# A change to a kernel

A Trainium2 kernel in Tile for eight cores. Each change is traced through the code before it is run; then its result is given, and at the end why.

## The inputs

From the reference program:

~~~python
kernel_name = 'mk_recurrent_d1_jaxref_r4_894da2'
_drawn_inputs = setup_float32
def setup_float32(seed: int=0):
    np.random.seed(seed)
    _w = jnp.asarray
    def _L0_attn_setup():
        import jax, jax.numpy as jnp
        import numpy as np
        HIDDEN = 512
        KEY = 512
        EPS = 1e-05
        key = jax.random.key(0)
        k1, k2, k3 = jax.random.split(key, 3)
        B, S = (4, 512)
        x = jax.random.normal(k1, (B, S, HIDDEN), dtype=jnp.float32)
        bq = 1.0 / np.sqrt(HIDDEN)
        qkv = jax.random.uniform(k2, (HIDDEN, KEY * 3), minval=-bq, maxval=bq, dtype=jnp.float32)
        bo = 1.0 / np.sqrt(KEY)
        o_proj = jax.random.uniform(k3, (KEY, HIDDEN), minval=-bo, maxval=bo, dtype=jnp.float32)
        gamma = jnp.ones((HIDDEN,), dtype=jnp.float32)
        beta = jnp.zeros((HIDDEN,), dtype=jnp.float32)
        return {'x': x, 'qkv': qkv, 'o_proj': o_proj, 'gamma': gamma, 'beta': beta}
    _L0_attn_in = _L0_attn_setup()
    def _L0_ffn_setup():
        import jax, jax.numpy as jnp
        import numpy as np
        from jax import lax
        E = 8
        K = 2
        D = 512
        H = 352
        NS = 2
        B, T = (2, 512)
        EPS = 1e-20
        HS = H * NS
        def _silu(v):
            return v * jax.nn.sigmoid(v)
        key = jax.random.key(0)
        ks = jax.random.split(key, 8)
        s = 0.02
        return {'x': jax.random.normal(ks[0], (B, T, D), jnp.float32), 'router_w': jax.random.normal(ks[1], (E, D), jnp.float32) * 0.006, 'wg': jax.random.normal(ks[2], (E, D, H), jnp.float32) * s, 'wu': jax.random.normal(ks[3], (E, D, H), jnp.float32) * s, 'wd': jax.random.normal(ks[4], (E, H, D), jnp.float32) * s, 'sg': jax.random.normal(ks[5], (D, HS), jnp.float32) * s, 'su': jax.random.normal(ks[6], (D, HS), jnp.float32) * s, 'sd': jax.random.normal(ks[7], (HS, D), jnp.float32) * s}
    _L0_ffn_in = _L0_ffn_setup()
    _d = {'L0_attn_x': _L0_attn_in['x'], 'L0_attn_qkv': _L0_attn_in['qkv'], 'L0_attn_o_proj': _L0_attn_in['o_proj'], 'L0_attn_gamma': _L0_attn_in['gamma'], 'L0_attn_beta': _L0_attn_in['beta'], 'L0_ffn_router_w': _L0_ffn_in['router_w'], 'L0_ffn_wg': _L0_ffn_in['wg'], 'L0_ffn_wu': _L0_ffn_in['wu'], 'L0_ffn_wd': _L0_ffn_in['wd'], 'L0_ffn_sg': _L0_ffn_in['sg'], 'L0_ffn_su': _L0_ffn_in['su'], 'L0_ffn_sd': _L0_ffn_in['sd']}
    _x0 = _d['L0_attn_x']
    _d['L0_attn_x'] = jax.random.normal(jax.random.fold_in(jax.random.key(0), 1), (4, 1024, 512), dtype=_x0.dtype)
    del _x0
    return _d
def setup_float32(seed=0):
    import zlib
    import numpy as np
    out = dict(_drawn_inputs(seed))
    spreads = {'L0_attn_gamma': (1.0, 0.6), 'L0_attn_beta': (0.0, 0.8)}
    factors = {'L0_attn_qkv': 8.0,
     'L0_attn_o_proj': 8.0,
     'L0_ffn_router_w': 4.543,
     'L0_ffn_wg': 3.986,
     'L0_ffn_wu': 3.902,
     'L0_ffn_wd': 3.905}
    for name, (base, spread) in spreads.items():
        noise = np.random.default_rng([zlib.crc32(name.encode()), seed]).standard_normal(out[name].shape)
        drawn = base * np.exp(spread * noise) if base else spread * noise
        out[name] = jnp.asarray(drawn.astype(out[name].dtype))
    for name, factor in factors.items():
        out[name] = (out[name] * factor).astype(out[name].dtype)
    return out
def setup_inputs():
    return {k: jnp.asarray(v).astype(jnp.bfloat16) for k, v in setup_float32(0).items()}
~~~

## The kernel

This version passes the check below. Parts that the changes do not touch are left out, as marked.

~~~python
import numpy as np
import concourse.bass as bass
import concourse.tile as tile
from concourse import mybir
from concourse.libnrt import (
    PhysicalAddress,
    get_dma_mask_from_physical,
    logical_to_physical_core_id,
)
from concourse.masks import make_identity
BF = mybir.dt.bfloat16
FH = mybir.dt.float16
F32 = mybir.dt.float32
I32 = mybir.dt.int32
U32 = mybir.dt.uint32
ALU = mybir.AluOpType
ACT = mybir.ActivationFunctionType
AX = mybir.AxisListType.X
PSUM = bass.MemoryType.PSUM
P = 128
D = 512
KT = 4
E = 8
H = 352
HS = 704
NJ = 4
EPS = 1e-5
NEG = -1e30
SCALE = 1.0 / float(np.sqrt(512.0))
HT = [(0, 128), (128, 128), (256, 96)]
C = 176
NS = C * E
BIG = 65536.0
DX = D + E
CR = C - 64
EL = E - 2
NY = EL * C
ST = [(i * 128, min(128, HS - i * 128)) for i in range(6)]
WB = 5
def input_shard_spec():
    return {"L0_attn_x": (("core_a", "core_b"), None, None)}
def kernel(tc, ins, outs):
# ... lines 43 to 52 left out
    sel_tab = nc.inline_tensor(
        np.stack([np.tile(np.float32([[SCALE, 0.0, 1.0, 0.0]]), (P, 1)), np.tile(np.float32([[0.0, 1.0, 0.0, 1.0]]), (P, 1))])
# ... lines 55 to 58 left out
    xd = nc.dram_tensor("xn_rows", [NJ * P, DX], FH)
    yd = nc.dram_tensor("yd_slots", [NY + 1, D], BF)
    with (
        tc.sbuf_pool(name="const", bufs=1) as cp,
        tc.sbuf_pool(name="work", bufs=2) as wp,
        tc.tile_pool(name="ps1", bufs=8, space=PSUM) as ps1,
        tc.manual_schedule(engines={mybir.EngineType.PE, mybir.EngineType.Activation, mybir.EngineType.DVE}),
    ):
        def bank(shape, dt=F32):
            return ps1.tile(shape, dt, name="bank", tag="mm")
        fins = [cp.tile([P, D], BF, name=f"fin{j}") for j in range(NJ)]
        sg = cp.tile([P, KT, HS], BF, name="sg", tag="L0")
        su = cp.tile([P, KT, HS], BF, name="su", tag="L1")
        sd = cp.tile([P, 6, D], BF, name="sd", tag="L2")
        hS = cp.tile([P, 6, NJ * P], BF, name="hS", tag="L3")
        with tc.manual_schedule():
            wz = cp.tile([P, D], BF, name="wz")
            dve.memset(wz[:], 1.0)
            zt = cp.tile([P, DX], FH, name="zt")
            dve.memset(zt[:], 0.0)
            rw_sb = cp.tile([E, D], BF, name="rw_sb")
            act.dma_start(out=rw_sb[:], in_=ins["L0_ffn_router_w"][:, :])
            gam = cp.tile([P, KT], BF, name="gam")
            bet = cp.tile([P, KT], BF, name="bet")
            sel = cp.tile([P, 4], F32, name="sel")
            hsel = cp.tile([P, 1], F32, name="hsel")
            xv = x[0].rearrange("(j h p) d -> h p j d", j=NJ, h=2, p=P)
            x_own = [cp.tile([P, D], BF, name=f"x_own{j}") for j in range(NJ)]
            x_oth = cp.tile([P, NJ, D], BF, name="x_oth")
            wl = cp.tile([P, KT, D], BF, name="wl", tag="d4")
            wks = cp.tile([P, D], BF, name="wks")
            wos = cp.tile([P, KT, P], BF, name="wos")
            SA = 3 * P
            def load_shared(dst, name, c0, c1):
                sp.dma_start(out=dst[:, :, c0:c1], in_=ins[name][:, c0:c1].rearrange("(k p) h -> p k h", p=P))
# ... lines 94 to 112 left out
            for e in range(E):
                wg.append(cp.tile([P, KT, H], BF, name="wg_", tag="wg", bufs=WB))
                wu.append(cp.tile([P, KT, H], BF, name="wu_", tag="wu", bufs=WB))
                wd.append(cp.tile([P, 3, D], BF, name="wd_", tag="wd", bufs=WB))
            def load_expert(e):
                d = sp.dma_start(out=wg[e][:], in_=ins["L0_ffn_wg"][e].rearrange("(k p) h -> p k h", p=P))
                if e == 1:
                    tc.add_manual_dep(d.ins, rows0.ins.name, mybir.DependencyInfo(mybir.DependencyClass.Sync, mybir.DependencyReason.DATA),
                                      reason="rows first")
                sp.dma_start(out=wu[e][:], in_=ins["L0_ffn_wu"][e].rearrange("(k p) h -> p k h", p=P))
                sp.dma_start(out=wd[e][:, 0:2, :], in_=ins["L0_ffn_wd"][e, 0:256, :].rearrange("(k p) h -> p k h", p=P))
                sp.dma_start(out=wd[e][0:96, 2, :], in_=ins["L0_ffn_wd"][e, 256:352, :])
            idb = cp.tile([P, P], BF, name="idb")
            make_identity(nc, idb[:])
            idh = cp.tile([P, P], FH, name="idh")
            dve.tensor_copy(idh[:], idb[:])
            mhalf = cp.tile([P, NJ], F32, name="mhalf")
            pool.memset(mhalf[:], -0.5)
            ones = cp.tile([P, P], BF, name="ones")
            pool.memset(ones[:], 1.0)
            ioe_i = cp.tile([P, E], I32, name="ioe_i")
            pool.iota(ioe_i[:], pattern=[[1, E]], base=0, channel_multiplier=0)
            rid_i = cp.tile([P, NJ], I32, name="rid_i")
            pool.iota(rid_i[:], pattern=[[P, NJ]], base=1, channel_multiplier=1)
            tri = cp.tile([P, P], BF, name="tri")
# ... lines 138 to 140 left out
            xs = cp.tile([P, NJ, DX], FH, name="xs")
            rid = cp.tile([P, NJ], FH, name="rid")
            pool.tensor_copy(rid[:], rid_i[:])
            iot_i = cp.tile([P, D], I32, name="iot_i", tag="a4")
            pool.iota(iot_i[:], pattern=[[1, D]], base=0, channel_multiplier=0)
            iot = cp.tile([P, D], FH, name="iot")
            pool.tensor_copy(iot[:], iot_i[:])
            ioe = cp.tile([P, E], F32, name="ioe")
            ioc = cp.tile([P, E], F32, name="ioc")
            dve.tensor_copy(ioe[:], ioe_i[:])
            dve.tensor_scalar(out=ioc[:], in0=ioe[:], scalar1=float(C), scalar2=None, op0=ALU.mult)
            def transp(dst, src, ident, dt, eng):
                pt = bank([P, KT, P], dt)
                for k in range(KT):
                    pe.transpose(pt[:, k, :], src[:, k * P : (k + 1) * P], ident)
                if eng == "v":
                    dve.tensor_copy(dst, pt[:])
                else:
                    act.copy(dst, pt[:])
            def spin(n):
                pz = bank([P, D])
                for i in range(n):
                    pe.matmul(pz[:], lhsT=wz[:, 0:P], rhs=wz[:], start=True, stop=True)
            xn = xs[:, :, 0:D]
            gates = xs[:, :, D : D + E]
            rwT = cp.tile([P, KT, E], BF, name="rwT")
# ... lines 167 to 171 left out
            xrT = cp.tile([P, KT, NJ * P], BF, name="xrT", tag="a4")
            for j in range(NJ):
                transp(xrT[:, :, j * P : (j + 1) * P], x_own[j], idb[:], BF, "s")
            spin(4)
            plg = bank([P, NJ + 1, E])
            for k in range(KT):
                pe.matmul(plg[:, NJ, :], lhsT=ones[:], rhs=rwT[:, k, :], start=(k == 0), stop=(k == KT - 1))
# ... lines 179 to 182 left out
            sumw = cp.tile([P, E], F32, name="sumw")
            act.copy(sumw[:], plg[:, NJ, :])
            mv = cp.tile([P, 2, NJ, 2], F32, name="mv")
            ve = cp.tile([P, NJ], F32, name="ve")
            r1 = cp.tile([P, NJ], F32, name="r1")
            ve2 = cp.tile([P, 2, NJ], F32, name="ve2")
            rr = cp.tile([P, 2, NJ], F32, name="rr")
            nb = cp.tile([P, 2, NJ], F32, name="nb")
            def stats(w, j, src):
                st = wp.tile([P, 6], F32, name="st", bufs=4)
                dve.bn_stats(st[:], src)
                dve.bn_aggr(mv[:, w, j, :], st[:])
            def norm1(h):
                s2 = slice(2 * h, 2 * h + 2)
                dve.tensor_scalar(out=ve[:, s2], in0=mv[:, 0, s2, 1], scalar1=EPS, scalar2=None, op0=ALU.add)
                pool.tensor_tensor(out=r1[:, s2], in0=ve[:, s2], in1=mhalf[:, 0:2], op=ALU.pow)
            def xnorm(j):
                dve.tensor_scalar(out=xn[:, j, :], in0=x_own[j][:], scalar1=mv[:, 0, j, 0:1], scalar2=r1[:, j : j + 1],
                                  op0=ALU.subtract, op1=ALU.mult)
            def norm2(w):
                pool.tensor_scalar(out=ve2[:, w], in0=mv[:, w, :, 1], scalar1=1.0 + EPS, scalar2=EPS * EPS, op0=ALU.mult, op1=ALU.add)
                pool.tensor_tensor(out=rr[:, w], in0=ve2[:, w], in1=mhalf[:], op=ALU.pow)
            stats(0, 0, x_own[0][:])
            stats(0, 1, x_own[1][:])
            norm1(0)
            stats(0, 2, x_own[2][:])
            xnorm(0)
            xnorm(1)
            stats(0, 3, x_own[3][:])
            norm1(1)
            norm2(0)
            xnT = cp.tile([P, KT, NJ * P], FH, name="xnT", tag="b4")
            def xn_t(j):
                transp(xnT[:, :, j * P : (j + 1) * P], xn[:, j, :], idh[:], FH, "s")
            wlT = cp.tile([P, KT, D], BF, name="wlT", tag="c4")
            def wl_t(t):
                transp(wlT[:, :, t * P : (t + 1) * P], wl[:, t, :], idb[:], BF, "s")
# ... lines 220 to 222 left out
            SH = [P, NJ, E]
            lg = cp.tile(SH, F32, name="lg")
            lg2 = cp.tile(SH, F32, name="lg2")
            nmr = cp.tile([P, NJ], F32, name="nmr")
            xnorm(2)
            xnorm(3)
            dve.scalar_tensor_tensor(out=nmr[:], in0=mv[:, 0, :, 0], scalar=-1.0, in1=r1[:], op0=ALU.mult, op1=ALU.mult)
            dve.tensor_tensor(out=lg[:], in0=plg[:, 0:NJ, :], in1=r1[:].unsqueeze(2).broadcast_to(SH), op=ALU.mult)
            dve.tensor_tensor(out=lg2[:], in0=sumw[:].unsqueeze(1).broadcast_to(SH), in1=nmr[:].unsqueeze(2).broadcast_to(SH), op=ALU.mult)
            dve.tensor_tensor(out=lg[:], in0=lg[:], in1=lg2[:], op=ALU.add)
            top = cp.tile([P, NJ, 8], F32, name="top")
            idx = cp.tile([P, NJ, 8], U32, name="idx")
# ... lines 235 to 238 left out
            ev = cp.tile(SH, F32, name="ev")
            ex = cp.tile(SH, F32, name="ex")
            dve.tensor_tensor(out=ev[:], in0=lg[:], in1=top[:, :, 0:1].broadcast_to(SH), op=ALU.subtract)
            idf = cp.tile([P, 2, NJ], F32, name="idf")
            dve.tensor_copy(idf[:].rearrange("p s j -> p j s"), idx[:, :, 0:2])
            oh = cp.tile([P, 2, NJ, E], F32, name="oh")
# ... lines 245 to 248 left out
            mm_ = cp.tile(SH, BF, name="mm_")
            dve.tensor_tensor(out=mm_[:], in0=oh[:, 0], in1=oh[:, 1], op=ALU.add)
            def up_half(w, i, g=None, c=None):
                o, n = ST[i]
                g = bank([P, D]) if g is None else g
                c = c or slice(0, D)
                for k in range(KT):
                    pe.matmul(g[0:n, c], lhsT=w[:, k, o : o + n], rhs=xnT[:, k, c], start=(k == 0), stop=(k == KT - 1))
                return g
            def up_act(i, g):
                n = ST[i][1]
                sl = wp.tile([P, D], BF, name="sl")
                act.activation(sl[0:n, :], g[0:n, :], ACT.Silu)
                return sl
            def up_mul(i, sl, u):
                n = ST[i][1]
                dve.tensor_tensor(out=hS[0:n, i, :], in0=sl[0:n, :], in1=u[0:n, :], op=ALU.mult)
            def shared_up(i):
                g = up_half(sg, i)
                sl = up_act(i, g)
                up_mul(i, sl, up_half(su, i))
# ... lines 270 to 278 left out
            sl0 = up_act(0, g0)
            prk = bank([P, NJ, E])
            pe.matmul(prk[:], lhsT=tri[:], rhs=mm_[:], start=True, stop=False)
            for j in range(NJ - 1):
# ... lines 283 to 289 left out
            sgu = cp.tile([P, KT, P], BF, name="sgu")
            ssum = cp.tile([P, NJ], F32, name="ssum")
            den = cp.tile([P, NJ], F32, name="den")
            ovf = cp.tile(SH, F32, name="ovf")
            sf = cp.tile([P, 2, NJ], F32, name="sf")
            slotg = cp.tile([P, 2, NJ], I32, name="slotg")
            exm = cp.tile(SH, F32, name="exm")
            dve.tensor_tensor(out=exm[:], in0=ex[:], in1=mm_[:], op=ALU.mult)
            dve.tensor_reduce(out=ssum[:], in_=ex[:], axis=AX, op=ALU.add)
            rk = cp.tile(SH, F32, name="rk")
            dve.scalar_tensor_tensor(out=rk[:], in0=prk[:], scalar=1.0, in1=mm_[:], op0=ALU.add, op1=ALU.mult)
            dve.tensor_scalar(out=ovf[:], in0=prk[:], scalar1=float(C), scalar2=BIG, op0=ALU.is_ge, op1=ALU.mult)
            dve.tensor_scalar(out=rk[:], in0=rk[:], scalar1=-1.0, scalar2=None, op0=ALU.add)
            dve.tensor_reduce(out=den[:], in_=exm[:], axis=AX, op=ALU.add)
            dve.tensor_tensor(out=ovf[:], in0=ovf[:], in1=prk[:], op=ALU.add)
            dve.scalar_tensor_tensor(out=den[:], in0=ssum[:], scalar=1e-20, in1=den[:], op0=ALU.mult, op1=ALU.add)
            dve.tensor_tensor(out=ovf[:], in0=ovf[:], in1=ioc[:].unsqueeze(1).broadcast_to(SH), op=ALU.add)
            dve.reciprocal(den[:], den[:])
            for s in range(2):
                dve.tensor_tensor(out=oh[:, s], in0=oh[:, s], in1=ovf[:], op=ALU.mult)
            dve.scalar_tensor_tensor(out=gates, in0=exm[:], scalar=0.5, in1=den[:].unsqueeze(2).broadcast_to(SH),
                                     op0=ALU.mult, op1=ALU.mult)
            dve.tensor_reduce(out=sf[:], in_=oh[:], axis=AX, op=ALU.add)
            dve.tensor_scalar(out=slotg[:], in0=sf[:], scalar1=float(NY), scalar2=None, op0=ALU.min)
            pcn = bank([P, E])
            cmx = cp.tile([P, 1], F32, name="cmx")
            flag = cp.tile([P, 1], I32, name="flag")
            for j in range(NJ):
                pe.matmul(pcn[:], lhsT=ones[:], rhs=mm_[:, j, :], start=(j == 0), stop=(j == NJ - 1))
            sp.dma_start(out=xd.ap().rearrange("(j p) d -> p j d", p=P), in_=xs[:])
            load_expert(0)
            oneh = [cp.tile([P, E // 2, NJ, C], FH, name="oneh", tag="xhT")]
            pidx = bank([P, E + E // 2])
            ident = cp.tile([P, E + E // 2], F32, name="ident")
            idxs = cp.tile([P, E + E // 2], I32, name="idxs")
            xm = [cp.tile([P, DX], FH, name=f"xm{e}") for e in range(E)]
            xr = [cp.tile([P, DX], FH, name=f"xr{q}") for q in range(E // 2)]
            def onehot(e):
                for j in range(NJ):
                    dve.tensor_scalar(out=oneh[e // 4][:, e % 4, j, :], in0=iot[:, 0:C], scalar1=rk[:, j, e : e + 1], scalar2=None, op0=ALU.is_equal)
            def slot_rows(q):
                for e in (2 * q, 2 * q + 1):
                    for j in range(NJ):
                        pe.matmul(pidx[:, e : e + 1], lhsT=oneh[e // 4][:, e % 4, j, 0:P], rhs=rid[:, j : j + 1], start=(j == 0), stop=(j == NJ - 1))
                for b in range(2):
                    h = slice(64 * b, 64 * b + 64)
                    for j in range(NJ):
                        pe.matmul(pidx[h, E + q : E + q + 1], lhsT=oneh[q // 2][:, 2 * (q % 2) + b, j, CR:C], rhs=rid[:, j : j + 1],
                                  start=(j == 0), stop=(j == NJ - 1))
            def slot_index(q0, q1):
                for c in (slice(2 * q0, 2 * q1), slice(E + q0, E + q1)):
                    dve.tensor_scalar(out=ident[:, c], in0=pidx[:, c], scalar1=-1.0, scalar2=None, op0=ALU.add)
                    dve.tensor_scalar(out=idxs[:, c], in0=ident[:, c], scalar1=0.0, scalar2=None, op0=ALU.max)
            last_load = [None]
            def load_xe(q):
                for dst, c in ((xm[2 * q], 2 * q), (xm[2 * q + 1], 2 * q + 1), (xr[q], E + q)):
                    last_load[0] = pool.indirect_dma_start(
                        out=dst[:], out_offset=None, in_=xd.ap(),
                        in_offset=bass.IndirectOffsetOnAxis(ap=idxs[:, c : c + 1], axis=0),
                        bounds_check=NJ * P - 1)
            onehot(0)
# ... lines 351 to 355 left out
            dve.tensor_reduce(out=cmx[:], in_=pcn[:], axis=AX, op=ALU.max)
            dve.tensor_scalar(out=flag[:], in0=cmx[:], scalar1=float(C), scalar2=None, op0=ALU.is_gt)
            mask = cp.tile([P, 2 * P], BF, name="mask")
            pool.memset(mask[:], 0.0)
            pool.affine_select(out=mask[:, 0:P], in_=mask[:, 0:P], compare_op=ALU.is_ge, fill=NEG,
                               base=0, pattern=[[-1, P]], channel_multiplier=1)
            keep = cp.tile([P, 2], F32, name="keep")
            pool.memset(keep[:], 1.0)
            pool.memset(keep[0:16, 1:2], 0.0)
            pool.memset(keep[64:80, 1:2], 0.0)
            def xhat(w, j):
                if w == 0 or j % 2 == 0:
                    src = x_own[j][:] if w == 0 else x_oth[:, j, :]
                    act.activation(xh[:, 2 * j + w, :], src, ACT.Identity, scale=rr[:, w, j : j + 1], bias=nb[:, w, j : j + 1])
                else:
                    pool.tensor_scalar(out=xh[:, 2 * j + 1, :], in0=x_oth[:, j, :], scalar1=mv[:, 1, j, 0:1], scalar2=rr[:, 1, j : j + 1],
                                       op0=ALU.subtract, op1=ALU.mult)
            dve.scalar_tensor_tensor(out=nb[:, 0], in0=mv[:, 0, :, 0], scalar=-1.0, in1=rr[:, 0], op0=ALU.mult, op1=ALU.mult)
            dve.tensor_copy(sgu[:, :, 0:64], sg[:, :, 640:704])
            dve.tensor_copy(sgu[:, :, 64:128], su[:, :, 640:704])
            gamf = cp.tile([P, KT], F32, name="gamf")
            betf = cp.tile([P, KT], F32, name="betf")
            fac = cp.tile([P, KT], F32, name="fac")
            mrg = cp.tile([P, KT, P], BF, name="mrg")
            mine = cp.tile([P, KT + 1, P], FH, name="mine")
            wvo = cp.tile([P, KT, P], FH, name="wvo")
            brep = cp.tile([P, KT, P], FH, name="brep")
            every = cp.tile([P, 8, KT + 1, P], FH, name="every")
            wl_t(1)
            wl_t(2)
            shared_up(2)
            slot_rows(0)
            slot_rows(1)
            slot_index(0, 2)
            load_xe(0)
            rows0 = last_load[0]
            load_xe(1)
            wl_t(3)
            shared_up(3)
            pk = bank([P, KT, P], BF)
            for k in range(KT):
                pe.transpose(pk[:, k, :], wks[:, k * P : (k + 1) * P], idb[:])
            dve.tensor_scalar(out=mrg[:], in0=wos[:], scalar1=sel[:, 3:4], scalar2=None, op0=ALU.mult)
            dve.scalar_tensor_tensor(out=mrg[:], in0=pk[:], scalar=sel[:, 2:3], in1=mrg[:], op0=ALU.mult, op1=ALU.add)
            shared_up(4)
            xh = cp.tile([P, 2 * NJ, D], FH, name="xh", tag="xh")
            xhat(0, 0)
            g5 = bank([P, D])
            for k in range(KT):
                pe.matmul(g5[:], lhsT=sgu[:, k, :], rhs=xnT[:, k, :], start=(k == 0), stop=(k == KT - 1))
            sl5 = wp.tile([P, D], BF, name="sl")
            act.activation(sl5[64:128, :], g5[0:64, :], ACT.Silu)
            dve.tensor_tensor(out=hS[64:128, 5, :], in0=sl5[64:128, :], in1=g5[64:128, :], op=ALU.mult)
            pm = bank([P, KT, P])
            for t in range(KT):
                for k in range(KT):
                    pe.matmul(pm[:, t, :], lhsT=wlT[:, k, t * P : (t + 1) * P], rhs=mrg[:, k, :], start=(k == 0), stop=(k == KT - 1))
            dve.tensor_copy(gamf[:], gam[:])
            dve.tensor_copy(betf[:], bet[:])
            dve.tensor_scalar(out=fac[:], in0=gamf[:], scalar1=sel[:, 1:2], scalar2=sel[:, 0:1], op0=ALU.mult, op1=ALU.add)
            dve.tensor_copy(brep[:], betf[:].unsqueeze(2).broadcast_to([P, KT, P]))
            dve.tensor_copy(wvo[:], pm[:])
            dve.tensor_tensor(out=mine[:, 0:KT], in0=pm[:], in1=fac[:].unsqueeze(2).broadcast_to([P, KT, P]), op=ALU.mult)
            for j in range(NJ):
                stats(1, j, x_oth[:, j, :])
            norm2(1)
            dve.scalar_tensor_tensor(out=nb[:, 1], in0=mv[:, 1, :, 0], scalar=-1.0, in1=rr[:, 1], op0=ALU.mult, op1=ALU.mult)
            dve.tensor_scalar(out=mask[:, P:], in0=mask[:, P:], scalar1=hsel[:], scalar2=None, op0=ALU.add)
            acc = cp.tile([P, NJ, D], BF, name="acc")
            def shared_down(j):
                py = bank([P, D])
                for i, (_, n) in enumerate(ST):
                    o = P - n
                    pe.matmul(py[:], lhsT=hS[o:P, i, j * P : (j + 1) * P], rhs=sd[o:P, i, :],
                              start=(i == 0), stop=(i == len(ST) - 1))
                act.activation(acc[:, j, :], py[:], ACT.Copy, scale=0.5)
            shared_down(0)
            xhat(0, 1)
            pb = bank([P, P])
            for k in range(KT):
                pe.matmul(pb[:], lhsT=brep[:, k, :], rhs=wvo[:, k, :], start=(k == 0), stop=(k == KT - 1))
            dve.tensor_copy(mine[:, KT, :], pb[:])
            shared_down(1)
            xhat(0, 2)
            xhat(0, 3)
            oneh.append(cp.tile([P, E // 2, NJ, C], FH, name="oneh", tag="xhT"))
            for e in range(4, E):
                onehot(e)
            shared_down(2)
            slot_rows(2)
            slot_rows(3)
            slot_index(2, 4)
            load_xe(2)
            load_xe(3)
            xhat(1, 0)
            shared_down(3)
            for j in range(1, NJ):
                xhat(1, j)
        fw = cp.tile([P, KT, HS], BF, name="fw", tag="L0")
        fd = cp.tile([P, 6, D], BF, name="fd", tag="L2")
        fh = cp.tile([P, 6, D], BF, name="fh", tag="L3")
        ctr = cp.tile([P, 1], F32, name="ctr")
        gse = cp.tile([P, NJ, E], F32, name="gse")
        gcol = cp.tile([P, NJ], F32, name="gcol")
        over = nc.values_load(flag[0:1, 0:1], min_val=0, max_val=1)
        with tc.If(over != 0):
            dve.memset(ctr[:], 0.0)
            dve.memset(slotg[:], NY)
            dve.memset(keep[:], 0.0)
            with tc.For_i(0, E, 1) as ei:
                sp.dma_start(out=fw[:, :, 0:H], in_=ins["L0_ffn_wg"][bass.ds(ei, 1)].rearrange("o (k p) h -> p (o k) h", p=P))
                sp.dma_start(out=fw[:, :, H:], in_=ins["L0_ffn_wu"][bass.ds(ei, 1)].rearrange("o (k p) h -> p (o k) h", p=P))
                sp.dma_start(out=fd[:, 0:2, :], in_=ins["L0_ffn_wd"][bass.ds(ei, 1), 0:256, :].rearrange("o (k p) h -> p (o k) h", p=P))
                sp.dma_start(out=fd[0:96, 2, :], in_=ins["L0_ffn_wd"][bass.ds(ei, 1), 256:352, :].rearrange("o p h -> p (o h)"))
                dve.tensor_scalar(out=cmx[:], in0=ctr[:], scalar1=1.0, scalar2=None, op0=ALU.add)
                dve.scalar_tensor_tensor(out=gse[:], in0=ioe[:].unsqueeze(1).broadcast_to(SH), scalar=ctr[:], in1=gates,
                                         op0=ALU.is_equal, op1=ALU.mult)
                dve.tensor_reduce(out=gcol[:], in_=gse[:], axis=AX, op=ALU.add)
                dve.tensor_copy(ctr[:], cmx[:])
                for i, (o, n) in enumerate(HT):
                    g, u = bank([P, D]), bank([P, D])
                    for dst, b0 in ((g, 0), (u, H)):
                        for k in range(KT):
                            pe.matmul(dst[0:n, :], lhsT=fw[:, k, b0 + o : b0 + o + n], rhs=xnT[:, k, :],
                                      start=(k == 0), stop=(k == KT - 1))
                    sl = wp.tile([P, D], BF, name="sl")
                    act.activation(sl[0:n, :], g[0:n, :], ACT.Silu)
                    dve.tensor_tensor(out=fh[0:n, i, :], in0=sl[0:n, :], in1=u[0:n, :], op=ALU.mult)
                for j in range(NJ):
                    py = bank([P, D])
                    for i, (o, n) in enumerate(HT):
                        pe.matmul(py[:], lhsT=fh[0:n, i, j * P : (j + 1) * P], rhs=fd[0:n, i, :],
                                  start=(i == 0), stop=(i == 2))
                    dve.scalar_tensor_tensor(out=acc[:, j, :], in0=py[:], scalar=gcol[:, j : j + 1], in1=acc[:, j, :],
                                             op0=ALU.mult, op1=ALU.add)
        with tc.collective(replica_groups=[list(range(8))], shared_outs=[every[:]], sems=1) as cc:
            cc.remote_dma_broadcast_einops(every[:].rearrange("p r k c -> p r (k c)"), mine[:].rearrange("p k c -> p (k c)"),
                                           remote_sem=cc.sems[0], repeat="R p f -> S p R f")
            cc.wait_inc(cc.sems[0], 16, acquire=[every[:]])
        with tc.manual_schedule():
            gm = [cp.tile([P, 1], F32, name=f"gm{e}") for e in range(E)]
            gr = [cp.tile([P, 1], F32, name=f"gr{q}") for q in range(E // 2)]
            xeT = [cp.tile([P, KT, C], FH, name="xeT", tag="xeT", bufs=4) for e in range(E)]
            for e in range(1, WB):
                load_expert(e)
            land = [cp.tile([P, 7, D], BF, name=f"land{j}", tag=f"L{j}") for j in range(NJ)]
            def xpose(e):
                transp(xeT[e][:, :, 0:P], xm[e], idh[:], FH, "s" if e % 2 else "v")
                dve.tensor_copy(gm[e][:], xm[e][:, D + e : D + e + 1])
            def xposer(q):
                pt = bank([P, KT, P], FH)
                for k in range(KT):
                    pe.transpose(pt[:, k, :], xr[q][:, k * P : (k + 1) * P], idh[:])
                dve.tensor_copy(xeT[2 * q][:, :, P:C], pt[:, :, P - CR : 64])
                act.copy(xeT[2 * q + 1][:, :, P:C], pt[:, :, 64 + P - CR : P])
                for b in range(2):
                    h = slice(64 * b, 64 * b + 64)
                    dve.tensor_copy(gr[q][h, :], xr[q][h, D + 2 * q + b : D + 2 * q + b + 1])
            hTs = {}
            def expert_up(e):
                hT = hTs[e] = wp.tile([P, 3, C], BF, name="hT", bufs=4)
                for i, (o, n) in enumerate(HT):
                    gu = bank([P, 2, C])
                    for s, w in ((0, wg[e]), (1, wu[e])):
                        for k in range(KT):
                            pe.matmul(gu[0:n, s, :], lhsT=w[:, k, o : o + n], rhs=xeT[e][:, k, :],
                                      start=(k == 0), stop=(k == KT - 1))
                    sl = wp.tile([P, C], BF, name="sle")
                    act.activation(sl[0:n, :], gu[0:n, 0, :], ACT.Silu)
                    dve.tensor_tensor(out=hT[0:n, i, :], in0=sl[0:n, :], in1=gu[0:n, 1, :], op=ALU.mult)
            def evac(out, py, g, eng):
                if eng == "v":
                    if g is None:
                        dve.tensor_copy(out, py)
                    else:
                        dve.tensor_scalar(out=out, in0=py, scalar1=g, scalar2=None, op0=ALU.mult)
                elif g is None:
                    act.copy(out, py)
                else:
                    act.activation(out, py, ACT.Copy, scale=g)
            ym, yr = {}, {}
            def down_main(e):
                py = bank([P, D])
                for i, (o, n) in enumerate(HT):
                    pe.matmul(py[:], lhsT=hTs[e][0:n, i, 0:P], rhs=wd[e][0:n, i, :], start=(i == 0), stop=(i == 2))
                ym[e] = wp.tile([P, D], BF, name="ym")
                evac(ym[e][:], py[:], gm[e][:] if e < EL else None, "s" if e % 2 else "v")
                if e < EL:
                    pool.dma_start(out=yd.ap()[e * C : e * C + P, :], in_=ym[e][:])
            def down_rest(q):
                py = bank([P, D])
                for i, (o, n) in enumerate(HT):
                    for b in range(2):
                        pe.matmul(py[64 * b : 64 * b + 64, :], lhsT=hTs[2 * q + b][0:n, i, CR:C], rhs=wd[2 * q + b][0:n, i, :],
                                  start=(i == 0), stop=(i == 2))
                yr[q] = wp.tile([P, D], BF, name="yr")
                evac(yr[q][:], py[:], gr[q][:] if 2 * q < EL else None, "v")
                if 2 * q < EL:
                    for b in range(2):
                        e = 2 * q + b
                        pool.dma_start(out=yd.ap()[e * C + P : (e + 1) * C, :], in_=yr[q][64 * b + P - CR : 64 * b + 64, :])
            pick = [cp.tile([P, D], FH, name=f"pick{i}") for i in range(3)]
            def selectors():
                q = E // 2 - 1
                for i, (c, g) in enumerate(((E - 2, gm[E - 2]), (E - 1, gm[E - 1]), (E + q, gr[q]))):
                    dve.tensor_tensor(out=g[:], in0=g[:], in1=keep[:, i // 2 : i // 2 + 1], op=ALU.mult)
                    dve.tensor_scalar(out=pick[i][:], in0=iot[:], scalar1=ident[:, c : c + 1], scalar2=g[:], op0=ALU.is_equal, op1=ALU.mult)
            def combine(j):
                pf = A[j]["pf"] = bank([P, D])
                pe.matmul(pf[:], lhsT=idb[:], rhs=acc[:, j, :], start=True, stop=False)
                for i, y in enumerate((ym[E - 2], ym[E - 1], yr[E // 2 - 1])):
                    pe.matmul(pf[:], lhsT=pick[i][:, j * P : (j + 1) * P], rhs=y[:], start=False, stop=(i == 2))
            xhT = cp.tile([P, KT, 2 * NJ * P], FH, name="xhT", tag="xhT")
            xg = cp.tile([P, KT, NJ * P], FH, name="xg", tag="c4")
            q2 = cp.tile([P, KT, NJ * P], FH, name="q2", tag="e4")
            xb = cp.tile([P, NJ, D], FH, name="xb", tag="d4")
            A = [dict() for _ in range(NJ)]
            def xhat_t(t):
                transp(xhT[:, :, t * P : (t + 1) * P], xh[:, t, :], idh[:], FH, "v" if t % 4 >= 2 else "s")
            def queries(k):
                xho = xhT[:].rearrange("p k (j s q) -> p k j s q", s=2, q=P)
                dve.tensor_scalar(out=xg[:, k, :].rearrange("p (j q) -> p j q", q=P), in0=xho[:, k, :, 0, :],
                                  scalar1=gamf[:, k : k + 1], scalar2=betf[:, k : k + 1], op0=ALU.mult, op1=ALU.add)
            def q2proj(t):
                pq = bank([P, D])
                for k in range(KT):
                    pe.matmul(pq[:], lhsT=every[:, 2 * t, k, :], rhs=xg[:, k, :],
                              start=(k == 0), stop=(k == KT - 1))
                if t % 2:
                    act.activation(q2[:, t, :], pq[:], ACT.Copy, scale=gamf[:, t : t + 1])
                else:
                    dve.tensor_scalar(out=q2[:, t, :], in0=pq[:], scalar1=gamf[:, t : t + 1], scalar2=None, op0=ALU.mult)
            def residual(j):
                dve.tensor_tensor(out=xb[:, j, :].rearrange("p (r c) -> p r c", r=4), in0=xn[:, j, :].rearrange("p (r c) -> p r c", r=4),
                                  in1=every[:, 1::2, KT, :], op=ALU.add)
            def scores(j):
                W = 256 * (j + 1)
                a = A[j]
                a["sc"] = []
                for c0 in range(0, W, D):
                    n = min(D, W - c0)
                    sc = bank([P, D])
                    a["sc"].append((sc, c0, n))
                    last = c0 + n == W
                    for k in range(KT):
                        pe.matmul(sc[:, 0:n], lhsT=q2[:, k, j * P : (j + 1) * P], rhs=xhT[:, k, c0 : c0 + n],
                                  start=(k == 0), stop=(k == KT - 1))
                        if last and k == 0:
                            pe.matmul(sc[:, n - 256 : n], lhsT=idb[:], rhs=mask[:], start=False, stop=False)
            def smax(j):
                a = A[j]
                a["nm"] = wp.tile([P, 2], F32, name="nm")
                for i, (sc, c0, n) in enumerate(a["sc"]):
                    dve.tensor_reduce(out=a["nm"][:, i : i + 1], in_=sc[:, 0:n], axis=AX, op=ALU.max, negate=True)
                if len(a["sc"]) == 2:
                    dve.tensor_tensor(out=a["nm"][:, 0:1], in0=a["nm"][:, 0:1], in1=a["nm"][:, 1:2], op=ALU.min)
            def sexp(j):
                a = A[j]
                a["l"] = wp.tile([P, 2], F32, name="l", bufs=4)
                a["pr"] = wp.tile([P, 8 * P], FH, name="pr")
                for i, (sc, c0, n) in enumerate(a["sc"]):
                    act.activation(a["pr"][:, c0 : c0 + n], sc[:, 0:n], ACT.Exp, bias=a["nm"][:, 0:1], accum_out=a["l"][:, i : i + 1])
            def snorm(j):
                l = A[j]["l"]
                if len(A[j]["sc"]) == 2:
                    dve.tensor_tensor(out=l[:, 0:1], in0=l[:, 0:1], in1=l[:, 1:2], op=ALU.add)
                dve.reciprocal(l[:, 0:1], l[:, 0:1])
            def ptrans(j):
                a = A[j]
                a["pT"] = bank([P, 8 * P], FH)
                for t in range(2 * (j + 1)):
                    pe.transpose(a["pT"][:, t * P : (t + 1) * P], a["pr"][:, t * P : (t + 1) * P], idh[:])
            def pcopy(j):
                a = A[j]
                W = 256 * (j + 1)
                a["pTs"] = wp.tile([P, 8 * P], FH, name="pTs")
                act.copy(a["pTs"][:, 0:W], a["pT"][:, 0:W])
            def context(j):
                a = A[j]
                nk = 2 * (j + 1)
                a["pc"] = bank([P, KT, P])
                for k in range(KT):
                    for t in range(nk):
                        pe.matmul(a["pc"][:, k, :], lhsT=xh[:, t, k * P : (k + 1) * P], rhs=a["pTs"][:, t * P : (t + 1) * P],
                                  start=(t == 0), stop=(t == nk - 1))
            def ccopy(j):
                a = A[j]
                a["ctx"] = wp.tile([P, KT, P], FH, name="ctx")
                act.copy(a["ctx"][:], a["pc"][:])
            def oproj(j):
                a = A[j]
                a["po"] = bank([P, D])
                for k in range(KT):
                    pe.matmul(a["po"][:], lhsT=a["ctx"][:, k, :], rhs=every[:, 1::2, k, :], start=(k == 0), stop=(k == KT - 1))
            def oadd(j):
                dve.scalar_tensor_tensor(out=xb[:, j, :], in0=A[j]["po"][:], scalar=A[j]["l"][:, 0:1], in1=xb[:, j, :],
                                         op0=ALU.mult, op1=ALU.add)
            def gather(j, s):
                pool.indirect_dma_start(
                    out=acc[:, j, :], out_offset=None, in_=yd.ap(),
                    in_offset=bass.IndirectOffsetOnAxis(ap=slotg[:, s, j : j + 1], axis=0),
                    bounds_check=NY, compute_op=ALU.add)
            def tanh(j):
                A[j]["th"] = wp.tile([P, D], FH, name="th")
                act.activation(A[j]["th"][:], A[j]["pf"][:], ACT.Tanh)
            def final(j):
                gg = wp.tile([P, D], FH, name="gg")
                dve.scalar_tensor_tensor(out=gg[:], in0=A[j]["th"][:], scalar=1.0, in1=A[j]["pf"][:], op0=ALU.add, op1=ALU.mult)
                dve.tensor_tensor(out=gg[:], in0=gg[:], in1=xb[:, j, :], op=ALU.mult)
                dve.tensor_tensor(out=fins[j][:], in0=gg[:], in1=x_own[j][:], op=ALU.add)
            xpose(0)
            xpose(1)
            xposer(0)
            expert_up(0)
            for t in range(0, 4):
                xhat_t(t)
            expert_up(1)
            down_main(0)
            load_expert(5)
            xpose(2)
            xpose(3)
            xposer(1)
            for t in range(4, 8):
                xhat_t(t)
            down_main(1)
            for k in range(KT):
                queries(k)
            down_rest(0)
            expert_up(2)
            load_expert(6)
            q2proj(0)
            q2proj(1)
            expert_up(3)
            down_main(2)
            load_expert(7)
            xpose(4)
            xpose(5)
            xposer(2)
            q2proj(2)
            down_main(3)
            down_rest(1)
            expert_up(4)
# ... lines 698 to 700 left out
            expert_up(5)
            down_main(4)
            residual(2)
            residual(3)
            xpose(6)
            xpose(7)
            xposer(3)
            down_main(5)
            down_rest(2)
            for s in range(2):
# ... lines 711 to 717 left out
            sexp(3)
            down_main(6)
            down_main(7)
            down_rest(3)
            snorm(3)
            ptrans(3)
            pcopy(3)
        ov = out.rearrange("b (j h p) d -> j p b h d", j=NJ, h=2, p=P)
        with tc.collective(replica_groups=[list(range(8))], shared_outs=[t[:] for t in land], sems=NJ) as cc, tc.manual_schedule():
            def collect(j):
                for arm in tc.SwitchCoreId([mybir.EngineType.Pool, mybir.EngineType.SP]):
                    me = arm.logical % 8
                    if me == 0:
                        if j == NJ - 1:
                            cc.wait_entry_barrier(synchronizes=[t[:] for t in land])
                        tot = 0
                        for r in range(1, 8):
                            src = logical_to_physical_core_id(arm.logical + r, arm.node_id_4, trn_type="TRN2")
                            tot += bin(get_dma_mask_from_physical(src, arm.pa.phys)).count("1")
                        cc.wait_inc(cc.sems[j], tot, acquire=[land[j][:]])
                        sp.dma_start(out=ov[j][:, 0, 0, :], in_=fins[j][:])
                        sp.dma_start(out=ov[j][:, 0, 1, :], in_=land[j][:, 0, :])
                        for b in range(1, 4):
                            sp.dma_start(out=ov[j][:, b, :, :], in_=land[j][:, 2 * b - 1 : 2 * b + 1, :])
                    else:
                        dst = logical_to_physical_core_id(arm.logical - me, arm.node_id_4, trn_type="TRN2")
                        pa = PhysicalAddress.from_phys(dst, node_id=arm.node_id_4)
                        cc.remote_dma(
                            land[j][:, me - 1, :], fins[j][:], remote_sem=cc.sems[j],
                            pid=pa.pnc, routing_id=pa.rid,
                            dma_engine_mask=get_dma_mask_from_physical(arm.pa.phys, dst),
                        )
# ... lines 750 to 800 left out
~~~

## The check

Each version is built for the chip and then run in the instruction-level simulator with its race detector on. The run must end, and the outputs must be finite and agree with the reference within bounds. A version can fail by a data race, a semaphore race, a deadlock, NaN or inf, wrong values, a read of memory that it has not written, or a refusal by the build. The simulator fills memory that was never written with NaN and refuses most reads of bytes that still belong to an earlier tile. Tile gives a tile its slot at its first write; tiles of one tag take their slots in the order in which the code first writes them, while other ready work may be reordered; a deadlock over slots is found when the kernel is built. The race detector takes semaphore waits and drains, with what follows from them, as order. Queue order serves between TensorE's matmuls and transposes, except in the row-tile case below; on another engine it does not order a compute instruction's write after an earlier compute instruction's read, whatever the distance. It also counts as data races, when nothing orders them, two engines on one PSUM bank and 32-partition quadrant, reads included; two matmuls from different row tiles of one tiling mode into one bank and quadrant; and two Pool instructions in which different Q7 cores both read or both write the same 16 partitions, the cores being counted from each operand's start partition. A wait on an engine's compute instruction covers its earlier compute instructions. Most reads of SBUF or PSUM bytes last written under another tensor's name are refused, padding included.

## Change 1, to the kernel above

~~~diff
--- before.py
+++ after.py
@@ -416,10 +416,7 @@
             dve.tensor_copy(brep[:], betf[:].unsqueeze(2).broadcast_to([P, KT, P]))
             dve.tensor_copy(wvo[:], pm[:])
             dve.tensor_tensor(out=mine[:, 0:KT], in0=pm[:], in1=fac[:].unsqueeze(2).broadcast_to([P, KT, P]), op=ALU.mult)
-            for j in range(NJ):
-                stats(1, j, x_oth[:, j, :])
-            norm2(1)
-            dve.scalar_tensor_tensor(out=nb[:, 1], in0=mv[:, 1, :, 0], scalar=-1.0, in1=rr[:, 1], op0=ALU.mult, op1=ALU.mult)
+            oneh.append(cp.tile([P, E // 2, NJ, C], FH, name="oneh", tag="xhT"))
             dve.tensor_scalar(out=mask[:, P:], in0=mask[:, P:], scalar1=hsel[:], scalar2=None, op0=ALU.add)
             acc = cp.tile([P, NJ, D], BF, name="acc")
             def shared_down(j):
@@ -435,22 +432,21 @@
             for k in range(KT):
                 pe.matmul(pb[:], lhsT=brep[:, k, :], rhs=wvo[:, k, :], start=(k == 0), stop=(k == KT - 1))
             dve.tensor_copy(mine[:, KT, :], pb[:])
+        with tc.collective(replica_groups=[list(range(8))], shared_outs=[every[:]], sems=1) as cc:
+            cc.remote_dma_broadcast_einops(every[:].rearrange("p r k c -> p r (k c)"), mine[:].rearrange("p k c -> p (k c)"),
+                                           remote_sem=cc.sems[0], repeat="R p f -> S p R f")
+            cc.wait_inc(cc.sems[0], 16, acquire=[every[:]])
+        with tc.manual_schedule():
             shared_down(1)
             xhat(0, 2)
-            xhat(0, 3)
-            oneh.append(cp.tile([P, E // 2, NJ, C], FH, name="oneh", tag="xhT"))
             for e in range(4, E):
                 onehot(e)
             shared_down(2)
-            slot_rows(2)
-            slot_rows(3)
-            slot_index(2, 4)
-            load_xe(2)
-            load_xe(3)
-            xhat(1, 0)
+            xhat(0, 3)
             shared_down(3)
-            for j in range(1, NJ):
-                xhat(1, j)
+            for j in range(NJ):
+                stats(1, j, x_oth[:, j, :])
+            norm2(1)
         fw = cp.tile([P, KT, HS], BF, name="fw", tag="L0")
         fd = cp.tile([P, 6, D], BF, name="fd", tag="L2")
         fh = cp.tile([P, 6, D], BF, name="fh", tag="L3")
@@ -488,10 +484,6 @@
                                   start=(i == 0), stop=(i == 2))
                     dve.scalar_tensor_tensor(out=acc[:, j, :], in0=py[:], scalar=gcol[:, j : j + 1], in1=acc[:, j, :],
                                              op0=ALU.mult, op1=ALU.add)
-        with tc.collective(replica_groups=[list(range(8))], shared_outs=[every[:]], sems=1) as cc:
-            cc.remote_dma_broadcast_einops(every[:].rearrange("p r k c -> p r (k c)"), mine[:].rearrange("p k c -> p (k c)"),
-                                           remote_sem=cc.sems[0], repeat="R p f -> S p R f")
-            cc.wait_inc(cc.sems[0], 16, acquire=[every[:]])
         with tc.manual_schedule():
             gm = [cp.tile([P, 1], F32, name=f"gm{e}") for e in range(E)]
             gr = [cp.tile([P, 1], F32, name=f"gr{q}") for q in range(E // 2)]
@@ -667,17 +659,27 @@
             xpose(1)
             xposer(0)
             expert_up(0)
-            for t in range(0, 4):
+            slot_rows(2)
+            slot_rows(3)
+            slot_index(2, 4)
+            load_xe(2)
+            for t in range(0, 8, 2):
                 xhat_t(t)
+            dve.scalar_tensor_tensor(out=nb[:, 1], in0=mv[:, 1, :, 0], scalar=-1.0, in1=rr[:, 1], op0=ALU.mult, op1=ALU.mult)
+            xhat(1, 1)
             expert_up(1)
+            xhat(1, 0)
+            xhat(1, 2)
+            xhat(1, 3)
+            load_xe(3)
             down_main(0)
             load_expert(5)
             xpose(2)
             xpose(3)
             xposer(1)
-            for t in range(4, 8):
+            down_main(1)
+            for t in (1, 5, 3, 7):
                 xhat_t(t)
-            down_main(1)
             for k in range(KT):
                 queries(k)
             down_rest(0)
~~~

### Trace

1. Hunks in order.
 - Hunk 1: removes `stats(1, j, ...)`, `norm2(1)` and the `nb[:, 1]` line from the first block; moves the `oneh.append` tile call (tag `xhT`) up.
 - Hunk 2: closes the first `manual_schedule` after `mine[:, KT, :]`, puts the `every` collective there, opens a new block. `slot_rows(2)`, `slot_rows(3)`, `slot_index(2, 4)`, `load_xe(2)`, `load_xe(3)` and `xhat(1, *)` leave; `xhat(0, 3)` goes after `shared_down(2)`; stats and `norm2(1)` end the block.
 - Hunk 3: deletes the collective after the `If`.
 - Hunk 4: after `expert_up(0)` come the slot work, even `xhat_t`, `nb[:, 1]` and `xhat(1, 1)`; after `expert_up(1)` come the other `xhat(1, *)` and `load_xe(3)`; odd `xhat_t` follow `down_main(1)`. PSUM tile `pidx` lives longer.

2. Is `mine` complete when broadcast? Planes 0 to 3 come from `mine[:, 0:KT]`, plane 4 from `dve.tensor_copy(mine[:, KT, :], pb[:])`. Both precede the collective in the code, so the send has tracked writers. `every` has no shared tag, so a peer's early landing meets no older tile. Its wait, `cc.wait_inc(cc.sems[0], 16, acquire=[every[:]])`, moves with the send, and the first printed readers, `q2proj(0)` and `residual(2)`, are far later.

3. Can the earlier wait hang eight cores? Each core's send reads local `mine` only: `pm`, `pb`, `fac`. None of these waits for another core. Even if the waiting engine is Pool, what queues behind it includes `norm2(1)` and the gathers; nothing in the send needs them. One wait, one target of 16, one semaphore: no second increment stream was added.

4. Tag `xhT`, one slot: oneh[0], oneh[1], xhT. First write of oneh[1] is `onehot(4)`, after `slot_rows(0)` and `slot_rows(1)` read oneh[0]. The early tile call takes no slot. Its last readers are the `slot_rows(3)` matmuls; the first write of `xhT` is the ACT copy in `xhat_t(0)`. PE order is slot_rows(2), slot_rows(3), then transposes, so the wait of that copy is on earlier PE work. The line `for t in range(0, 8, 2)` is after `load_xe(2)`. Bytes e=4..7, j=0..3, C=176 are all written by the four `onehot` calls.

5. Does `pidx` held over the `If` and `expert_up(0)` starve the eight `mm` banks? It is first written in `slot_rows(0)`. Until the old `slot_rows(2)`, later banks were two for `shared_up(3)`, `pk`, two for `shared_up(4)`, `g5`, `pm`, three `shared_down`, `pb`: 11, more than 8, so slots cannot be a strict ring. Seven remain. Fallback uses g, u, py; xpose one each, xposer one, `expert_up(0)` three in turn, all freed by DVE or ACT copies that wait on earlier PE work. No bank there is freed by something behind `slot_index(2, 4)`.

6. `pidx` values: start matmuls for columns 4..7 and 10, 11 clear written bits in the bank but, as the Trainium skill's PSUM page says, not data; each j=0..3 group finishes before the next starts in its quadrants. Columns 0..3, 8, 9 were consumed by `slot_index(0, 2)`. The two 64-column halves use full-K rows, so no differing row tiles. DVE reads follow the PE writes through a tracked dependency.

7. Gathers: `load_xe(2)` reads idxs columns 4, 5, 10; `load_xe(3)` 6, 7, 11, all written by `slot_index(2, 4)`. Consumers are `xpose(4)`, `xpose(5)`, `xposer(2)`, then 6, 7, 3, all later. `selectors` reads `ident` 6, 7, 11; its call is left out, so its place cannot be seen.

8. xh: row 2j+w. Even trips t=0, 2, 4, 6 read rows from `xhat(0, 0..3)`, all issued, including the moved `xhat(0, 3)`. Odd trips 1, 5, 3, 7 read `xhat(1, 0)`, `(1, 2)`, `(1, 1)`, `(1, 3)`, all issued before `down_main(0)`. `queries(0)` reads only s=0 columns; the scores over all columns are defined to be called later, in left-out lines.

9. Is `nb[:, 1]` there for ACT? `xhat(1, 0)` and `xhat(1, 2)` read it; the DVE line precedes them. `rr[:, 1]` comes from `norm2(1)`, and `mv[:, 1]` from four stats trips in the block before. `xhat(1, 1)` on Pool uses mv and rr only, SBUF operands starting at partition 0, so each Q7 core stays on its own partitions. `st` has four buffers.

10. Pool order: load_xe(2), xhat(1,1), xhat(1,3), load_xe(3), then the yd write of `down_main(0)`. Each needs only earlier work. `load_expert(5)` waits for `down_rest(0)`, which needs no later SP load.

11. Fallback `If` touches `keep`, `slotg`, `acc`, `xnT`, `gates`, not `pidx`, oneh[1], `xh` or `mv`. `acc` is complete after `shared_down(3)`, before it.

12. No fault found. The riskiest access is the `xhT` slot after late `slot_rows(3)`, closed by its place before the first `xhat_t`. Forecast: the run ends with agreeing values; residual doubt is a bank live across the `If` and the left-out calls.

Verdict before the run: it passes the check (chance of passing: 82 in 100).

### Result

The version deadlocked.

~~~text
concourse.bass_interp.DeadlockException: Deadlock detected!
Tile bank_777 (needed by I-753, BassTileConditionalBlock from kernel.py::457) is waiting for a slot of tag 'mm' of pool 'ps1' (bufs=8); only 1 of that tag's slots is held (by bank_444), but this control-flow block can't start until as many are free as its body uses.
Tile wg__171 (needed by I-1072, InstDMACopy from kernel.py::118) is waiting for a slot of tag 'wg' of pool 'const' (bufs=5); all of that tag's slots are held by wg__156, wg__159, wg__162, wg__165, wg__168.
If the tiles on a line above must be live at the same time, raise bufs= for their tag or give some of them another tag.
Core 0, ins I-886, InstMatmult from kernel.py::155 deadlocked waiting for instruction I-753, BassTileConditionalBlock from kernel.py::457 to start in instruction I-886
Core 0, ins I-886, InstMatmult from kernel.py::155 deadlocked waiting for instruction I-832, InstMatmult from kernel.py::483 to start in instruction I-886
Core 0, ins I-887, InstMatmult from kernel.py::155 deadlocked waiting for instruction I-886, InstMatmult from kernel.py::155 to start in instruction I-887
Core 0, ins I-887, InstMatmult from kernel.py::155 deadlocked waiting for instruction I-832, InstMatmult from kernel.py::483 to start in instruction I-887
Core 0, ins I-888, InstMatmult from kernel.py::155 deadlocked waiting for instruction I-886, InstMatmult from kernel.py::155 to start in instruction I-888
Core 0, ins I-889, InstMatmult from kernel.py::155 deadlocked waiting for instruction I-887, InstMatmult from concourse/kerne
~~~

## Trying a fix

The message says the conditional block I-753 (kernel.py::457) needs bank_777 of tag mm and cannot start while bank_444 holds one of 8 slots; the block wants as many free as its body uses. Printed code identifies bank_444 as pidx: slot_rows(0) writes it before the If, and the change moves slot_rows(2), slot_rows(3) and slot_index(2, 4) behind expert_up(0), after it. The body calls bank for g and u in three HT trips and py in four: 10 calls, enough for all 8 slots. So the If waits for slot_index(2, 4), which is queued behind it. I-886, a transpose at line 155, and wg__171 only queue behind that; the message is cut after I-889. No printed tile else in ps1 spans the If. The second half needs its own bank, taken after the If; moving the slot work back would undo the change.

~~~diff
--- before.py
+++ after.py
@@ -660,4 +660,5 @@
             xposer(0)
             expert_up(0)
+            pidx = bank([P, E + E // 2])
             slot_rows(2)
             slot_rows(3)
~~~

The closures read the rebound pidx, so the old bank ends at slot_index(0, 2) and all 8 are free at the If. The new bank gets columns 4 to 7, 10 and 11 written on all 128 partitions, exactly what slot_index(2, 4) reads. After expert_up(0), earlier banks are freed by copies that need only earlier work. The risk left is a second fault hidden by the deadlock, in the moved collective or in left-out calls. Chance of passing: 85 in 100.

The patched version passed the check.

The run confirms that releasing the first `pidx` bank before the `If` ends the deadlock, and that values agree with no race reported; it was not run on a chip. The patch cures the fault for the check. It keeps the whole change and gives up only a second bank allocation of tag `mm`. Reusing banks inside the `If` body, so that it needs at most seven, is another place to mend.

## Why change 1 failed

The deciding rule is in the message: a control-flow block whose tiles of a tag are all first written inside it, as here, starts only when as many slots of that tag are free as its body uses. It is scheduled as one unit, so slots freed within it do not lower that demand. In the passing kernel all four `slot_rows` calls and both `slot_index` calls stood before the `If`, which released `pidx` in time.

On a chip. The build stops while the instructions are being ordered, so no program exists and nothing reaches a chip.

The trace in hindsight. Step 5 went wrong. It asked the right question, whether `pidx` held over the `If` starves the banks, then wrote "Seven remain. Fallback uses g, u, py". It counted names instead of `bank(...)` calls and took slots as needed one at a time, each freed in turn inside the block. Unrolling the static loops gives 3 × 2 + 4 = 10, above eight, so the block waits for all eight slots, and the seven that remain are not enough.

The claim "No bank there is freed by something behind `slot_index(2, 4)`" looked away from `pidx` itself, which is freed only after that call. Step 11 repeated this by checking that the block does not touch `pidx`, when holding the slot was enough. Step 5's count of later banks was also short by one: `wl_t(3)` takes a bank through `transp`, so there are 12, not 11. Its remark that the slots are no strict ring is unaffected.

Step 3's notion of an engine standing in the wait was also loose: the default `cc.wait_inc` executes nothing and holds later users of `every`. Its conclusion stands.

To carry over. When a change moves the last use of a pooled tile past a `tc.If` whose body does not use that tile, count the tiles of that tag the body uses with its Python loops unrolled, and treat them as needed before the block starts; where these are all first written inside the block, as here, such a tile held across it must leave that many slots free, and where the count reaches `bufs=`, as here, no such tile may be held across it.
